# A change to a kernel

A Trainium2 kernel in raw Bass. Each change is traced through the code before it is run; then its result is given, and at the end why.

## The inputs

From the reference program:

~~~python
kernel_name = 'mk_perceiver_d1_seqx_r2_0e7c76'
~~~

The reference program's inputs, by name, type and shape:

~~~text
x: float32 [8, 128, 512]
ctx_1024: float32 [8, 2048, 512]
L0_xattn_wq: float32 [512, 512]
L0_xattn_wk: float32 [512, 512]
L0_xattn_wv: float32 [512, 512]
L0_xattn_wo: float32 [512, 512]
L0_xattn_rel_bias: float32 [32, 16]
L0_attn_ln1_w: float32 [512]
L0_attn_ln2_w: float32 [512]
L0_attn_Wq: float32 [512, 512]
L0_attn_Wk: float32 [512, 512]
L0_attn_Wv: float32 [512, 512]
L0_attn_Wg: float32 [512, 512]
L0_attn_Wo: float32 [512, 512]
L0_attn_gamma: float32 [16]
L0_attn_gn_w: float32 [512]
L0_attn_gn_b: float32 [512]
L0_attn_gate_w: float32 [1408, 512]
L0_attn_up_w: float32 [1408, 512]
L0_attn_down_w: float32 [512, 1408]
L0_ffn_w_router: float32 [512, 8]
L0_ffn_b_router: float32 [8]
L0_ffn_w1: float32 [8, 512, 2048]
L0_ffn_b1: float32 [8, 2048]
L0_ffn_w2: float32 [8, 2048, 512]
L0_ffn_b2: float32 [8, 512]
~~~

## The kernel

This version passes the check below. Parts that the changes do not touch are left out, as marked.

~~~python
from contextlib import ExitStack
import concourse.bass as bass
from concourse import mybir
F32 = mybir.dt.float32
F32R = mybir.dt.float32r
I32 = mybir.dt.int32
U32 = mybir.dt.uint32
ALU = mybir.AluOpType
ACT = mybir.ActivationFunctionType
AX = mybir.AxisListType
P = 128
B, T, D = 8, 128, 512
# ... lines 13 to 18 left out
C = SRC // CS
# ... lines 20 to 24 left out
E = 8
F = 2048
FT = F // P
Q = FT // 4
MT = B * T // P + E
RING_BANKS = 5
# ... lines 31 to 51 left out
def ring_plan():
    place, user, last, count = {}, {}, {}, 0
    for t in range(STEPS):
# ... lines 55 to 57 left out
        for kind, n in turn:
            if 0 <= n < LAST_T:
                for j in range(HG):
                    at = count % RING_BANKS
                    place[kind, HG * n + j] = at
                    user[kind, HG * n + j] = last.get(at, ("none", 0))
                    last[at] = (kind, HG * n + j)
# ... lines 65 to 73 left out
def attention_phase(nc, env):
    bank = env["bank"]
    ring, misc, kv_bank, o_bank = bank[0:RING_BANKS], bank[5], bank[6], bank[7]
    ident = env["ident"]
    with ExitStack() as ctx:
        def sb(name, shape, dt=F32):
            return ctx.enter_context(nc.sbuf_tensor(name, shape, dt))
        def sem(name):
            return ctx.enter_context(nc.semaphore(name))
        w_hi, w_lo, h_hi, h_lo = env["w_hi"], env["w_lo"], env["h_hi"], env["h_lo"]
        x_res, z, ln1 = env["x_res"], env["z"], env["ln1_sb"]
        r_mv, r_small, r_eps = env["r_mv"], env["r_small"], env["r_eps"]
        wkv_hi, wkv_lo = [w[:].rearrange("p s c n -> p (s c) n") for w in (w_hi, w_lo)]
        ctx_hi, ctx_lo = [h[:].rearrange("p c b t -> p (c b t)").rearrange("p (u c s) -> p u c s", u=2, c=DC)
                          for h in (h_hi, h_lo)]
# ... lines 89 to 92 left out
        bias = x_res[:, 0:4].rearrange("p b d -> p (b d)").rearrange("p (u j w) -> p u j w", u=2, j=HG)
        shift0 = x_res[:, 4:8].rearrange("p b d -> p (b d)").rearrange("p (u j s t) -> p u j s t", u=2, j=HG, s=2)
# ... lines 95 to 117 left out
        normed, turned, copied = sem("normed"), sem("turned"), sem("copied")
# ... lines 119 to 143 left out
        with nc.Block() as block:
            @block.sync
            def _(sp):
# ... lines 147 to 168 left out
                def load_shift0(i):
                    if i < 2:
                        sp.wait_ge(q_mm, B)
                    else:
                        last = (i - 2) // G * C * G + (i - 2) % G
                        sp.wait_ge(shifted, HG * (last + 1))
# ... lines 175 to 184 left out
                sp.dma_start(ident[:], env["ident_in"][:]).then_inc(ident_in, 16)
# ... lines 186 to 197 left out
                for t in range(STEPS):
# ... lines 199 to 222 left out
                    if t == BIAS_FREE:
                        sp.wait_ge(biased, HG * G * B)
                        sp.wait_ge(x_stored, 16 * (1 + B // 2))
                        sp.dma_start(x_res[:, 0:B // 2], env["x_dram"].rearrange("b t d -> t b d")[:, 0:B // 2]
# ... lines 227 to 230 left out
                    if t == SHIFT0_FREE:
                        sp.wait_ge(shifted, HG * (LAST_U + G))
                        sp.wait_ge(x_stored, 16 * B)
                        sp.dma_start(x_res[:, B // 2:B - 1], env["x_dram"].rearrange("b t d -> t b d")[:, B // 2:B - 1]
                                     ).then_inc(res_in[1], 16)
            @block.gpsimd
            def _(pool):
                def low_part(n, i):
                    pool.wait_ge(ctx_hi_done, n * DC + i + 1)
                    pool.tensor_tensor(ctx_lo[:, n % 2, i, :], raw[:, i % 2] if n else ctx0[:, i],
                                       ctx_hi[:, n % 2, i, :].bitcast(F32), ALU.subtract).then_inc(ctx_lo_done, 1)
                def first_shift(i):
                    pool.wait_ge(shift0_in[i % 2], 16 * (i // 2 + 1))
                    pool.wait_ge(shift_out, i + 1)
                    for s in range(2):
                        pool.tensor_tensor(shift0[:, i % 2, :, s, :], shift0[:, i % 2, :, s, :], shift[:, i % G],
                                           ALU.add).then_inc(shift0_done, 1)
                def add_up(u):
# ... lines 249 to 252 left out
                    if c == 0:
                        if b:
                            pool.wait_ge(total_mm, (b - 1) * G + g + 1)
                        pool.tensor_tensor(total[:, g], parts[0], parts[1], ALU.add).then_inc(add_step, 1)
                        parts = parts[2:]
                    for i, part in enumerate(parts):
                        pool.wait_ge(add_step, adds_done(u) - len(parts) + i)
                        pool.tensor_tensor(total[:, g], total[:, g], part, ALU.add).then_inc(add_step, 1)
# ... lines 261 to 274 left out
            def _(act):
                def high_part(n, i):
# ... lines 277 to 282 left out
                    act.activation(ctx_hi[:, n % 2, i, :], raw[:, i % 2] if n else ctx0[:, i], ACT.Copy
                                   ).then_inc(ctx_hi_done, 1)
                def keep_k(t):
# ... lines 286 to 291 left out
                    act.activation(k[:, n % C, g, :], kv_bank[:], ACT.Copy).then_inc(kv_out, 1)
                def keep_v(t):
# ... lines 294 to 297 left out
                    act.activation(v[:, n % (C + 1), g, :], (o_bank if t < LAG else kv_bank)[:], ACT.Copy
# ... lines 299 to 303 left out
                def keep_query(b):
                    act.wait_ge(q_mm, b + 1)
                    act.activation(q_home[b], misc[:].rearrange("p (g t) -> p g t", g=G), ACT.Copy).then_inc(q_done, 1)
                def high_weights(i):
                    act.wait_ge(wv_in if i else wk_in, 16)
                    for c in range(i * DC, (i + 1) * DC):
                        act.activation(wkv_hi[:, c, :], w_raw[:, c, :], ACT.Copy).then_inc(w_hi_done, 1)
                def keep_shift(i):
# ... lines 312 to 315 left out
                    act.activation(shift[:, g], misc[:].rearrange("p (j t) -> p j t", j=HG), ACT.Copy
# ... lines 317 to 323 left out
                def high_h(b):
                    act.wait_ge(turned, B + b + 1)
                    for c in range(DC):
                        cp = act.activation(h_hi[:, c, b, :], ring[b % RING_BANKS][:, c * T:(c + 1) * T], ACT.Copy,
# ... lines 328 to 333 left out
                for t in range(STEPS):
# ... lines 335 to 351 left out
                    if 0 <= t - RK_STEP < DC:
                        act.wait_ge(rk_in, 16)
                        act.wait_ge(kv_mm, 2 * LAST_T)
                        act.activation(w_hi[:, 0, t - RK_STEP, :], rk_raw[:, t - RK_STEP, :], ACT.Copy
# ... lines 356 to 362 left out
            def _(dve):
                def shift_scores(u):
# ... lines 365 to 373 left out
                    for j in range(HG):
# ... lines 375 to 377 left out
                        if c == 0:
                            i0 = 2
                            dve.tensor_tensor(pT[:, u % 2, j, 0:2], sc[:, 0:2], shift0[:, g % 2, j], ALU.add)
                        dve.tensor_tensor(pT[:, u % 2, j, i0:], sc[:, i0:],
                                          shift[:, g, j].unsqueeze(1).broadcast_to([P, ST - i0, T]), ALU.add
                                          ).then_inc(shifted, 1)
                def maxima(a):
                    m, g = divmod(a, G)
                    b, c = divmod(m, C)
                    for j in range(HG):
# ... lines 388 to 390 left out
                        if c == 0:
# ... lines 392 to 394 left out
                            dve.tensor_tensor(sc[:, 0:BW], sc[:, 0:BW], bias[:, i % 2, j, :], ALU.add
# ... lines 396 to 408 left out
                def divide(b):
                    dve.wait_ge(o_mm, (b + 1) * C * G)
                    dve.wait_ge(rinv_done, (b + 1) * G)
                    dve.tensor_tensor(aT[:], o_bank[:].rearrange("p (g t) -> p g t", g=G), aT[:], ALU.mult
                                      ).then_inc(o_done, 1)
                def residual(b):
                    dve.wait_ge(wo_mm, b + 1)
                    dve.wait_ge(x_in, 16 * (b + 1))
                    dve.tensor_tensor(x_row[:] if b < B - 1 else x_res[:, b, :], misc[:], x_row[:], ALU.add
                                      ).then_inc(x_done, 1)
                def moment(b):
# ... lines 420 to 423 left out
                    dve.bn_stats(stats[:, b, :], x_res[:, b, :]).then_inc(moments, 1)
                    dve.wait_ge(moments, MOMENT_AT[b])
                    dve.bn_aggr(r_mv[:, b, :], stats[:, b, :]).then_inc(moments, 1)
                def scales(part, first):
# ... lines 428 to 431 left out
                    dve.tensor_tensor(r_small[:, 4, part], r_small[:, 1, part], r_small[:, 1, part], ALU.mult
                                      ).then_inc(moments, 1)
                    dve.wait_ge(moments, n + 2)
                    dve.tensor_tensor(r_small[:, 2, part], r_small[:, 4, part], r_mv[:, part, 1], ALU.mult
                                      ).then_inc(moments, 1)
                def scales_end(part, first):
# ... lines 438 to 441 left out
                    dve.tensor_tensor(r_small[:, 6, part], r_small[:, 1, part], r_small[:, 5, part], ALU.mult
                                      ).then_inc(moments, 1)
                    dve.wait_ge(moments, n + 5)
                def normalise(b):
                    dve.tensor_scalar(normal[:, b, :], x_res[:, b, :], r_mv[:, b, 0:1], r_small[:, 6, b:b + 1],
                                      ALU.subtract, ALU.mult).then_inc(normed, 1)
                def low_h(b):
                    dve.wait_ge(h_hi_done, b + 1)
                    for c in range(DC):
                        lo = dve.scalar_tensor_tensor(out=h_lo[:, c, b, :], in0=ring[b % RING_BANKS][:, c * T:(c + 1) * T],
                                                      scalar=ln1[:, c:c + 1], in1=h_hi[:, c, b, :].bitcast(F32),
                                                      op0=ALU.mult, op1=ALU.subtract)
                    lo.then_inc(h_lo_done, 1)
                def low_weights(i):
                    for c in range(i * DC, (i + 1) * DC):
                        dve.wait_ge(w_hi_done, c + 1)
                        dve.tensor_tensor(wkv_lo[:, c, :], w_raw[:, c, :], wkv_hi[:, c, :].bitcast(F32), ALU.subtract
# ... lines 459 to 473 left out
                dve.tensor_scalar(table, misc[0:H, 0:BL], eps[0:H, 1:2], None, ALU.subtract).then_inc(table_done, 1)
# ... lines 475 to 477 left out
                for b in range(B):
                    dve.tensor_scalar(xs[:, b, :], xs[:, b, :], mv[:, b, 0:1], std[:, 1, b:b + 1], ALU.subtract, ALU.mult
                                      ).then_inc(normed, 1)
                for b in range(B):
                    dve.wait_ge(turned, b + 1)
                    dve.tensor_copy(xT[b // 4][:, b % 4], ring[b % RING_BANKS][:].rearrange("p (c t) -> p c t", c=DC)
                                    ).then_inc(copied, 1)
                for t in range(STEPS):
# ... lines 486 to 501 left out
                    if 0 <= t - RK_STEP - 1 < DC:
                        c = t - RK_STEP - 1
                        dve.wait_ge(w_hi_done, 2 * DC + c + 1)
                        dve.tensor_tensor(w_lo[:, 0, c, :], rk_raw[:, c, :], w_hi[:, 0, c, :].bitcast(F32), ALU.subtract
# ... lines 506 to 530 left out
            def _(pe):
# ... lines 532 to 559 left out
                def scores(a):
# ... lines 561 to 567 left out
                    if a == 0:
                        pe.wait_ge(copied, B)
# ... lines 570 to 612 left out
                def spread(i):
# ... lines 614 to 621 left out
                    for j in range(HG):
                        h = HG * g + j
                        mm = pe.transpose(misc[:, j * T:(j + 1) * T], mneg[:, h:h + 1].broadcast_to([P, P]), ident[:])
# ... lines 625 to 638 left out
                def turn_x():
                    pe.wait_ge(ident_in, 32)
                    for b in range(B):
                        pe.wait_ge(normed, b + 1)
                        if b >= RING_BANKS:
                            pe.wait_ge(copied, b - RING_BANKS + 1)
                        for c in range(DC):
                            mm = pe.transpose(ring[b % RING_BANKS][:, c * T:(c + 1) * T], xs[:, b, c * P:(c + 1) * P],
                                              ident[:])
                        mm.then_inc(turned, 1)
                def turn_h(b):
# ... lines 650 to 654 left out
                    for c in range(DC):
                        mm = pe.transpose(ring[b % RING_BANKS][:, c * T:(c + 1) * T], normal[:, b, c * P:(c + 1) * P],
                                          ident[:])
                    mm.then_inc(turned, 1)
                def query(b):
# ... lines 660 to 664 left out
                    pe.wait_ge(copied, b + 1)
# ... lines 666 to 710 left out
def retention_phase(nc, env):
    bank, ident, x_res, z = env["bank"], env["ident"], env["x_res"], env["z"]
# ... lines 713 to 715 left out
    SLOT = {name: i % 2 for i, (name, _) in enumerate(WEIGHTS)}
    NTH = {name: i for i, (name, _) in enumerate(WEIGHTS)}
    with ExitStack() as ctx:
        def sb(name, shape, dt=F32):
            return ctx.enter_context(nc.sbuf_tensor(name, shape, dt))
        def sem(name):
            return ctx.enter_context(nc.semaphore(name))
        h_hi, h_lo, w_hi, w_lo = env["h_hi"], env["h_lo"], env["w_hi"], env["w_lo"]
# ... lines 724 to 744 left out
        v_step = sem("r_v_step")
# ... lines 746 to 748 left out
        s_mm, p_done, y_mm, y_out = sem("r_s_mm"), sem("r_p_done"), sem("r_y_mm"), sem("r_y_out")
# ... lines 750 to 752 left out
        y_hi_done, y_lo_done = sem("r_y_hi"), sem("r_y_lo")
# ... lines 754 to 759 left out
        with nc.Block() as block:
            @block.sync
            def _(sp):
                for i, (name, src) in enumerate(WEIGHTS):
# ... lines 764 to 769 left out
            def _(pool):
                pool.dma_start(ahead[:], env["ahead_in"]).then_inc(c_in, 16)
                pool.dma_start(causal[:], env["causal_in"]).then_inc(c_in, 16)
                pool.dma_start(gam[:], env["gamma"].unsqueeze(0).broadcast_to([P, H])).then_inc(c_in, 16)
# ... lines 774 to 777 left out
            def _(act):
                def weights(name):
# ... lines 780 to 782 left out
                    for c in range(DC):
                        act.activation(w_hi[:, SLOT[name], c, :], w_raw[:, SLOT[name], c, :], ACT.Copy
                                       ).then_inc(w_hi_done, 1)
                weights("rq")
                act.wait_ge(v_step, 1)
# ... lines 788 to 790 left out
                act.wait_ge(v_step, 3)
# ... lines 792 to 795 left out
                for b in range(B):
# ... lines 797 to 802 left out
                    act.activation(yT[:, :, b, :], bank[6 + b % 2][:].rearrange("p (g t) -> p g t", g=G), ACT.Copy
                                   ).then_inc(y_out, 1)
# ... lines 805 to 810 left out
                for b in range(B):
                    act.wait_ge(gated, b + 1)
                    act.activation(h_hi[:, :, b, :], yT[:, :, b, :], ACT.Copy).then_inc(y_hi_done, 1)
# ... lines 814 to 820 left out
            def _(dve):
                count = [0]
                def step(ins):
                    count[0] += 1
                    ins.then_inc(v_step, 1)
                    dve.wait_ge(v_step, count[0])
                def weights(name):
                    for c in range(DC):
                        dve.wait_ge(w_hi_done, (NTH[name] - 1) * DC + c + 1)
                        dve.tensor_tensor(w_lo[:, SLOT[name], c, :], w_raw[:, SLOT[name], c, :],
                                          w_hi[:, SLOT[name], c, :].bitcast(F32), ALU.subtract).then_inc(w_lo_done, 1)
# ... lines 832 to 840 left out
                def decays():
                    dve.wait_ge(c_in, 96)
                    dve.tensor_scalar(gtmp[:, 0, :], gam[:], 0.0, None, ALU.min)
                    step(dve.scalar_tensor_tensor(out=gtmp[:, 1, :], in0=gam[:], scalar=-1.0, in1=gam[:], op0=ALU.mult,
                                                  op1=ALU.max))
                    dve.wait_ge(a_step, 2)
                    step(dve.tensor_tensor(gtmp[:, 1, :], gtmp[:, 0, :], gtmp[:, 3, :], ALU.subtract))
                    for h in range(H):
                        st = dve.tensor_scalar(decay[:, h, :], ahead[:], gtmp[:, 1, h:h + 1], None, ALU.mult)
                    step(st)
                for n, job in enumerate(jobs):
# ... lines 852 to 860 left out
                    if LAST_JOB["rk"] + 1 <= n < LAST_JOB["rk"] + 1 + B:
                        b = n - LAST_JOB["rk"] - 1
                        dve.tensor_scalar(z[:, b, :], x_res[:, b, :], mv[:, b, 0:1], small[:, 1, b:b + 1],
                                          ALU.subtract, ALU.mult)
                weights("ro")
                dve.wait_ge(a_step, 3)
                step(dve.tensor_tensor(decay[:], decay[:], causal[:].unsqueeze(1).broadcast_to([P, H, T]),
                                       ALU.mult))
                def weigh(b):
# ... lines 870 to 872 left out
                    for j in range(HG):
                        dve.tensor_tensor(pT[:, b % 2, j], bank[j][:].rearrange("p (g t) -> p g t", g=G),
                                          decay_of[:, j], ALU.mult).then_inc(p_done, 1)
                def pair_stats(b):
                    dve.wait_ge(y_out, b + 1)
# ... lines 878 to 891 left out
                step(dve.tensor_tensor(rows[:, 0, :], pmv[:, :, 0], bank[0][:, 0:G * B], ALU.subtract))
                step(dve.tensor_tensor(rows[:, 1, :], rows[:, 0, :], rows[:, 0, :], ALU.mult))
                step(dve.tensor_tensor(rows[:, 6, :], rows[:, 1, :], pmv[:, :, 1], ALU.add))
                moment = count[0]
                dve.wait_ge(a_step, 4)
                step(dve.reciprocal(rows[:, 3, :], rows[:, 2, :]))
                step(dve.tensor_tensor(rows[:, 4, :].rearrange("p (b g) -> p b g", g=G),
                                       rows[:, 3, :].rearrange("p (b g) -> p b g", g=G),
                                       gnw[:].unsqueeze(1).broadcast_to([P, B, G]), ALU.mult))
                step(dve.tensor_tensor(rows[:, 0, :], rows[:, 4, :], bank[0][:, 0:G * B], ALU.mult))
                step(dve.tensor_tensor(rows[:, 5, :].rearrange("p (b g) -> p b g", g=G),
                                       gnb[:].unsqueeze(1).broadcast_to([P, B, G]),
                                       rows[:, 0, :].rearrange("p (b g) -> p b g", g=G), ALU.subtract))
                assert moment == MOMENT, moment
                dve.wait_ge(gate_done, B)
                def gate(b):
                    for g in range(G):
                        m = b * G + g
                        sc = dve.tensor_scalar(yT[:, g, b, :], yT[:, g, b, :], rows[:, 4, m:m + 1],
                                               rows[:, 5, m:m + 1], ALU.mult, ALU.add)
                    sc.then_inc(scaled, 1)
                    dve.wait_ge(scaled, b + 1)
                    dve.tensor_tensor(yT[:, :, b, :], yT[:, :, b, :], gT[:, :, b, :], ALU.mult).then_inc(gated, 1)
                def gate_lo(b):
                    dve.wait_ge(y_hi_done, b + 1)
                    dve.tensor_tensor(h_lo[:, :, b, :], yT[:, :, b, :], h_hi[:, :, b, :].bitcast(F32), ALU.subtract
                                      ).then_inc(y_lo_done, 1)
                def keep(b):
                    dve.wait_ge(o_mm, b + 1)
                    dve.tensor_tensor(z[:, b, :], bank[2 + b % 2][:], z[:, b, :], ALU.add).then_inc(o_out, 1)
                    dve.wait_ge(o_out, b + 1)
                    dve.tensor_tensor(x_res[:, b, :], x_res[:, b, :], z[:, b, :], ALU.add)
# ... lines 924 to 932 left out
            def _(pe):
                def project(n, name, g, f):
# ... lines 935 to 941 left out
                    for i, (hs, ws) in enumerate(((h_hi, w_hi), (h_hi, w_lo), (h_lo, w_hi))):
# ... lines 943 to 959 left out
                def mix(b):
                    pe.wait_ge(p_done, (b + 1) * HG)
                    if b >= 2:
                        pe.wait_ge(y_out, b - 1)
# ... lines 964 to 969 left out
                for n, job in enumerate(jobs):
# ... lines 971 to 978 left out
                pe.wait_ge(v_step, MOMENT)
                pe.matmul(bank[1][:, 0:G * B], blk[:], rows[:, 6, :], start=True, stop=True).then_inc(var_mm, 1)
                for b in range(B):
                    pe.wait_ge(y_lo_done, b + 1)
                    if b >= 2:
                        pe.wait_ge(o_out, b - 1)
                    for i, (ys, ws) in enumerate(((h_hi, w_hi), (h_hi, w_lo), (h_lo, w_hi))):
# ... lines 986 to 989 left out
def glu_phase(nc, env):
    bank, ident, x_res, z = env["bank"], env["ident"], env["x_res"], env["z"]
# ... lines 992 to 996 left out
    with ExitStack() as ctx:
        def sb(name, shape, dt=F32):
            return ctx.enter_context(nc.sbuf_tensor(name, shape, dt))
        def sem(name):
            return ctx.enter_context(nc.semaphore(name))
# ... lines 1002 to 1033 left out
        normed, flipped, copied, logit_mm = sem("f_normed"), sem("f_turned"), sem("f_copied"), sem("f_logit_mm")
        with nc.Block() as block:
            @block.sync
            def _(sp):
                sp.dma_start(ln2[:], env["ln2"]).then_inc(ln2_in, 16)
                sp.dma_start(wr[:], env["w_router"].rearrange("(c p) e -> p c e", p=P)).then_inc(ln2_in, 16)
                for k, (i0, i1) in enumerate(PIECES):
                    for j, name in enumerate(("gate", "up")):
# ... lines 1042 to 1053 left out
                for n, at, size in ROUTE_INPUTS:
                    rows = env[n] if n == "before_in" else env[n].unsqueeze(0).broadcast_to([P, size])
                    sp.dma_start(arena[:, at:at + size], rows).then_inc(env["route_in"], 16)
# ... lines 1057 to 1063 left out
            def _(act):
                def weights(n):
                    i = n % IT
                    if n < IT:
                        for k, piece in enumerate(PIECES):
# ... lines 1069 to 1072 left out
                    for j in range(2):
                        cp = act.activation(gu_hi[:, n % 2, j], raw[:, j, :, i * P:(i + 1) * P], ACT.Copy)
                    cp.then_inc(gu_hi_done, 1)
                def tokens(half):
# ... lines 1077 to 1079 left out
                    for b in range(half * HALF, (half + 1) * HALF):
                        act.wait_ge(turned, b + 1)
                        for c in range(DC):
                            cp = act.activation(hT_hi[:, c, b % HALF * T:(b % HALF + 1) * T],
                                                bank[b % 2][:, c * T:(c + 1) * T], ACT.Copy, scale=ln2[:, c:c + 1])
# ... lines 1085 to 1088 left out
                for half in range(2):
# ... lines 1090 to 1094 left out
                    for i in range(IT):
# ... lines 1096 to 1104 left out
                        if half == 0:
                            act.wait_ge(down_in[i % RING], (i // RING + 1) * 16)
                            act.activation(down_hi[:, i, :], down[:, i % RING, :], ACT.Copy).then_inc(down_hi_done, 1)
                        act.wait_ge(prod_done, n + 1)
                        act.activation(aT_hi[:, i, :], prod[:, n % 2, :], ACT.Copy).then_inc(a_hi_done, 1)
# ... lines 1110 to 1112 left out
            def _(dve):
# ... lines 1114 to 1116 left out
                for b in range(B):
                    dve.tensor_scalar(z[:, b, :], z[:, b, :], scale[:, b:b + 1], None, ALU.mult).then_inc(scaled, 1)
                def weights(n):
                    i = n % IT
                    dve.wait_ge(gu_hi_done, n + 1)
                    for j in range(2):
                        sub = dve.tensor_tensor(gu_lo[:, n % 2, j], raw[:, j, :, i * P:(i + 1) * P],
                                                gu_hi[:, n % 2, j].bitcast(F32), ALU.subtract)
                    sub.then_inc(gu_lo_done, 1)
                def tokens(b):
                    dve.wait_ge(h_hi_done, b + 1)
                    for c in range(DC):
                        cols = slice(b % HALF * T, (b % HALF + 1) * T)
                        sub = dve.scalar_tensor_tensor(out=hT_lo[:, c, cols], in0=bank[b % 2][:, c * T:(c + 1) * T],
                                                       scalar=ln2[:, c:c + 1], in1=hT_hi[:, c, cols].bitcast(F32),
                                                       op0=ALU.mult, op1=ALU.subtract)
                    sub.then_inc(h_lo_done, 1)
                def narrowed(b):
                    dve.wait_ge(down_mm, b + 1)
                    dve.tensor_tensor(x_res[:, b, :], bank[6 + b % 2][:], x_res[:, b, :], ALU.add).then_inc(down_out, 1)
                def moment(b):
                    dve.wait_ge(down_out, b + 1)
                    dve.bn_stats(stats[:, b, :], x_res[:, b, :]).then_inc(moment_step, 1)
# ... lines 1140 to 1146 left out
                def normal(b):
                    dve.tensor_scalar(z[:, b, :], x_res[:, b, :], mv[:, b, 0:1], small[:, 1, b:b + 1],
                                      ALU.subtract, ALU.mult).then_inc(normed, 1)
                def keep_turned(b):
# ... lines 1151 to 1153 left out
                    dve.tensor_copy(xnT, bank[0][:].rearrange("p (c t) -> p c t", c=DC)).then_inc(copied, 1)
                for half in range(2):
# ... lines 1156 to 1167 left out
                    for i in range(IT):
# ... lines 1169 to 1181 left out
                        if half == 0:
                            dve.wait_ge(down_hi_done, i + 1)
                            dve.tensor_tensor(down_lo[:, i, :], down[:, i % RING, :], down_hi[:, i, :].bitcast(F32),
                                              ALU.subtract).then_inc(down_lo_done, 1)
                        dve.wait_ge(silu_done, n + 1)
                        dve.tensor_tensor(prod[:, n % 2, :], bank[4 + n % 2][:], prod[:, n % 2, :], ALU.mult
                                          ).then_inc(prod_done, 1)
                        dve.wait_ge(a_hi_done, n + 1)
                        dve.tensor_tensor(aT_lo[:, i, :], prod[:, n % 2, :], aT_hi[:, i, :].bitcast(F32),
                                          ALU.subtract).then_inc(a_lo_done, 1)
# ... lines 1192 to 1198 left out
            def _(pe):
                def turn(b):
# ... lines 1201 to 1203 left out
                    for c in range(DC):
                        mm = pe.transpose(bank[b % 2][:, c * T:(c + 1) * T], z[:, b, c * P:(c + 1) * P], ident[:])
                    mm.then_inc(turned, 1)
                def narrow(b):
# ... lines 1208 to 1210 left out
                    for i in range(IT):
# ... lines 1212 to 1218 left out
                        for k, (a, w) in enumerate(((aT_hi, down_hi[:]), (aT_lo, down_hi[:]), (aT_hi, down_lo[:]))):
# ... lines 1220 to 1222 left out
                def flip(b):
                    pe.wait_ge(normed, b + 1)
                    if b:
                        pe.wait_ge(copied, b)
                    for c in range(DC):
                        mm = pe.transpose(bank[0][:, c * T:(c + 1) * T], z[:, b, c * P:(c + 1) * P], ident[:])
                    mm.then_inc(flipped, 1)
                def logits(b):
                    pe.wait_ge(copied, b + 1)
# ... lines 1232 to 1239 left out
                for half in range(2):
                    pe.wait_ge(h_lo_done, (half + 1) * HALF)
                    for i in range(IT):
# ... lines 1243 to 1246 left out
                        for j in range(2):
                            for k, (w, h) in enumerate(((gu_hi, hT_hi), (gu_lo, hT_hi), (gu_hi, hT_lo))):
# ... lines 1249 to 1270 left out
ROUTE_INPUTS = (("before_in", 4096, P), ("iota_in", 4224, P), ("b_router", 4480, E), ("index_in", 4488, E),
# ... lines 1272 to 1283 left out
def load_b2(sp, env, e, s):
    sp.dma_start(env["b2_sb"][:, s, :], env["b2"][bass.ds(e, 1), :].broadcast_to([P, D])).then_inc(env["b2_in"][s], 16)
def expert_phase(nc, env):
    bank, ident, x_res = env["bank"], env["ident"], env["x_res"]
# ... lines 1288 to 1291 left out
    with ExitStack() as ctx:
        def sb(name, shape, dt=F32):
            return ctx.enter_context(nc.sbuf_tensor(name, shape, dt))
        def sem(name):
            return ctx.enter_context(nc.semaphore(name))
# ... lines 1297 to 1301 left out
        h_hi = sb("hslotT_hi", [P, FT, P], F32R)
        h_lo = sb("hslotT_lo", [P, FT, P], F32R)
        y = sb("y", [P, D])
        def part(at, size):
            return arena[:, at:at + size]
        def by_token(at):
            return part(at, B * E).rearrange("p (b e) -> p b e", b=B)
        before, iota, br, index, starts, tiles, lower = [part(at, size) for _, at, size in ROUTE_INPUTS]
        lower = lower.rearrange("p (e f) -> p e f", e=E)
        ones = part(4352, P)
        spot = part(4608, B * P).rearrange("p (b t) -> p b t", b=B)
        logit, hit, mine, pos = [by_token(5632 + i * B * E) for i in range(4)]
        top, first, slot_f, count, ntile, base, upto = [part(5888 + i * E, E) for i in range(7)]
        over = part(5952, E * E).rearrange("p (e f) -> p e f", e=E)
# ... lines 1316 to 1333 stand in the diff
            @block.sync
            def _(sp):
                def load_second(k, s, e):
                    for q in range(Q):
                        sp.wait_ge(w2_lo_done, k * Q - Q + q + 1)
                        load_w2(sp, env, e, q)
                    load_b2(sp, env, e, s)
                def rows(k):
                    sp.dma_start(xs[:], env["xs_dram"][bass.ds(k * P, P), :]).then_inc(xs_in, 16)
# ... lines 1343 to 1348 stand in the diff
                load_b2(sp, env, 0, 0)
                sp.wait_ge(x_out, 16 * B)
                rows(1)
                sp.wait_ge(v_step, ROUTED)
                sp.wait_ge(turned, 1)
                e = expert_of(sp, env, 1)
                load_w1(sp, env, e, 1)
                load_b1(sp, env, e, 1)
                load_second(1, 1, e)
                last = last_pair(sp)
                with sp.Fori(1, last + 1) as i:
                    for s in range(2):
                        k = i * 2 + s
                        e = expert_of(sp, env, k)
                        sp.wait_ge(up_mm, k * Q - Q)
                        load_w1(sp, env, e, s)
                        sp.wait_ge(down_mm, k - 1)
                        load_b1(sp, env, e, s)
                        rows(k)
                        store(k - 2, s, y_out[s])
                        load_second(k, s, e)
# ... lines 1370 to 1376 stand in the diff
                sp.wait_ge(stored, 16 * B)
            @block.gpsimd
            def _(pool):
                pool.memset(ones, 1.0).then_inc(ones_set, 1)
                pool.wait_ge(v_step, SLOTS)
                for b in range(B):
# ... lines 1383 to 1393 stand in the diff
                    for q in range(Q):
                        if q == 0 and (not isinstance(k, int) or k):
                            act.wait_ge(down_mm, k)
                        act.wait_ge(w2_in[q], k * 16 + 16)
                        for j in range(4 * q, 4 * q + 4):
                            cp = act.activation(w2_hi[:, j, :], w2[:, j, :], ACT.Copy)
                        cp.then_inc(w2_hi_done, 1)
                        if q == 0:
                            act.wait_ge(w1_in[s], (i + 1) * 32)
                        act.wait_ge(up_mm, k * Q + q + 1)
                        if not (isinstance(k, int) and k == 0 and q < 2):
                            act.wait_ge(h_lo_done, k * Q + q - 1)
                        for j in range(4 * q, 4 * q + 4):
                            ge = act.activation(h[:, q % 2, j % 4, :], bank[1 + q][:, j % 4 * P:(j % 4 + 1) * P],
                                                ACT.Gelu, bias=b1[:, s, j:j + 1])
                        ge.then_inc(gelu_done, 1)
                        act.wait_ge(gelu_done, k * Q + q + 1)
# ... lines 1411 to 1419 stand in the diff
                def step(ins):
                    steps[0] += 1
                    ins.then_inc(v_step, 1)
                    dve.wait_ge(v_step, steps[0])
                def all_tokens(row):
                    return row.unsqueeze(1).broadcast_to([P, B, E])
                def route():
                    dve.wait_ge(env["route_in"], 16 * len(ROUTE_INPUTS))
                    step(dve.tensor_tensor(logit, bank[1][:, 0:B * E].rearrange("p (b e) -> p b e", b=B), all_tokens(br),
                                           ALU.add))
                    step(dve.tensor_reduce(top, logit, AX.X, ALU.max))
                    step(dve.tensor_tensor(hit, logit, top.unsqueeze(2).broadcast_to([P, B, E]), ALU.is_lt))
                    step(dve.scalar_tensor_tensor(out=hit, in0=hit, scalar=float(E), in1=all_tokens(index), op0=ALU.mult,
                                                  op1=ALU.add))
                    step(dve.tensor_reduce(first, hit, AX.X, ALU.min))
                    step(dve.tensor_tensor(mine, all_tokens(index), first.unsqueeze(2).broadcast_to([P, B, E]),
                                           ALU.is_equal))
                    assert steps[0] == MINE
                    dve.wait_ge(rank_mm, 1)
                    step(dve.tensor_copy(count, bank[3][:, 0:E]))
                    step(dve.tensor_tensor(over, count.unsqueeze(2).broadcast_to([P, E, E]),
                                           starts.unsqueeze(1).broadcast_to([P, E, E]), ALU.is_gt))
                    step(dve.tensor_reduce(ntile, over, AX.X, ALU.add))
                    step(dve.tensor_scalar(ntile[:, 0:1], ntile[:, 0:1], 1.0, None, ALU.max))
                    step(dve.tensor_tensor(over, lower, ntile.unsqueeze(1).broadcast_to([P, E, E]), ALU.mult))
                    step(dve.tensor_reduce(base, over, AX.X, ALU.add))
                    dve.wait_ge(rank_mm, 2)
                    step(dve.tensor_tensor(pos, bank[2][:, 0:B * E].rearrange("p (b e) -> p b e", b=B),
                                           all_tokens(base), ALU.add))
                    step(dve.tensor_tensor(pos, pos, mine, ALU.mult))
                    step(dve.tensor_reduce(slot_f, pos, AX.X, ALU.add))
                    for b in range(B):
                        dve.tensor_scalar(spot[:, b, :], iota, slot_f[:, b:b + 1], None, ALU.is_equal
                                          ).then_inc(spot_done, 1)
                        if b == 0:
                            step(dve.tensor_copy(slot_u[:], slot_f))
                    step(dve.scalar_tensor_tensor(out=upto, in0=ntile, scalar=float(P), in1=base, op0=ALU.mult, op1=ALU.add))
                    assert steps[0] == SLOTS, steps
                    step(dve.tensor_scalar(te[:, 0:1], upto[:, E - 1:E], 1.0 / P, 1.0, ALU.mult, ALU.subtract))
                    step(dve.tensor_copy(last_tile[:], te[:, 0:1]))
                    step(dve.tensor_scalar(env["last_pair"][:], last_tile[:], 1, None, ALU.logical_shift_right))
                    step(dve.tensor_tensor(past, tiles.unsqueeze(2).broadcast_to([P, MT, E]),
                                           upto.unsqueeze(1).broadcast_to([P, MT, E]), ALU.is_ge))
# ... lines 1463 to 1468 stand in the diff
                    dve.tensor_copy(xT[:], bank[0][:].rearrange("p (c t) -> p c t", c=DC)).then_inc(copied, 1)
                def tile(k):
                    for q in range(Q):
                        fours = slice(4 * q, 4 * q + 4)
                        dve.wait_ge(w2_hi_done, k * Q + q + 1)
                        for j in range(4 * q, 4 * q + 4):
                            sub = dve.tensor_tensor(w2_lo[:, j, :], w2[:, j, :], w2_hi[:, j, :].bitcast(F32),
                                                    ALU.subtract)
                        sub.then_inc(w2_lo_done, 1)
                        dve.wait_ge(h_hi_done, k * Q + q + 1)
                        dve.tensor_tensor(h_lo[:, fours, :], h[:, q % 2], h_hi[:, fours, :].bitcast(F32),
                                          ALU.subtract).then_inc(h_lo_done, 1)
                def finish(k, s, i):
                    dve.wait_ge(down_mm, k + 1)
                    dve.wait_ge(b2_in[s], (i + 1) * 16)
                    if not isinstance(k, int) or k:
                        dve.wait_ge(y_out[1 - s], (i + s) * 16)
                    dve.tensor_tensor(y[:], bank[5 + s][:], b2[:, s, :], ALU.add).then_inc(y_done, 1)
                route()
                turn(0)
                for s in range(2):
# ... lines 1490 to 1503 stand in the diff
                    pe.wait_ge(xs_in, k * 16)
                    pe.wait_ge(copied, k)
                    for c in range(DC):
                        mm = pe.transpose(bank[0][:, c * P:(c + 1) * P], xs[:, c * P:(c + 1) * P], ident[:])
                    mm.then_inc(turned, 1)
                def widen(k, s, i):
                    pe.wait_ge(copied, k + 1)
                    pe.wait_ge(w1_in[s], (i + 1) * 32)
# ... lines 1512 to 1519 left out
                def narrow(k, s):
                    if not isinstance(k, int) or k > 1:
                        pe.wait_ge(y_done, k - 1)
                    for j in range(FT):
# ... lines 1524 to 1526 left out
                        for n, (a, w) in enumerate(((h_hi, w2_hi), (h_lo, w2_hi), (h_hi, w2_lo))):
# ... lines 1528 to 1534 left out
                def ranks():
                    pe.wait_ge(ones_set, 1)
                    pe.wait_ge(v_step, MINE)
# ... lines 1538 to 1541 left out
                    for b in range(B - 1):
                        mm = pe.matmul(bank[2][:, (b + 1) * E:B * E], ones,
                                       mine[:, b, :].unsqueeze(1).broadcast_to([P, B - 1 - b, E]), start=False,
                                       stop=(b == B - 2))
                    mm.then_inc(rank_mm, 1)
                def pick_first():
                    for c in range(DC):
                        for b in range(B):
                            if c == 0:
                                pe.wait_ge(spot_done, b + 1)
                            mm = pe.matmul(bank[0][:, c * P:(c + 1) * P], xn[:, b, c * P:(c + 1) * P], spot[:, b, :],
                                           start=(b == 0), stop=(b == B - 1))
                    mm.then_inc(turned, 1)
                ranks()
# ... lines 1556 to 1564 stand in the diff
    env["table_dram"] = nc.dram_tensor("bias_table", [H, BL], F32).ap()
    env["q_dram"] = nc.dram_tensor("q_scratch", [B, P, G, T], F32).ap()
    env["x_dram"] = nc.dram_tensor("x_scratch", [B, T, D], F32).ap()
    env["xs_dram"] = nc.dram_tensor("slots", [(MT + 1) * P, D], F32).ap()
    env["ctxT"] = ins["ctxT"].rearrange("b (c p) s -> b p c s", p=P)
    with ExitStack() as ctx:
        env["bank"] = [ctx.enter_context(nc.psum_tensor(f"bank{i}", [P, 512], F32)) for i in range(8)]
        env["ident"] = ctx.enter_context(nc.sbuf_tensor("ident", [P, P], F32))
        env["x_res"] = ctx.enter_context(nc.sbuf_tensor("x_res", [P, B, D], F32))
# ... lines 1574 to 1577 left out
        env["route_in"] = ctx.enter_context(nc.semaphore("f_route_in"))
        for name, n in (("w1_in", 2), ("w2_in", Q), ("b2_in", 2)):
            env[name] = [ctx.enter_context(nc.semaphore(f"e_{name}{i}")) for i in range(n)]
        with ExitStack() as layer:
            env["z_rms"] = layer.enter_context(nc.sbuf_tensor("z_rms", [P, 2, B], F32))
            with ExitStack() as shared:
                for name in ("w_hi", "w_lo"):
                    env[name] = shared.enter_context(nc.sbuf_tensor(name, [P, 2, DC, D], F32R))
                for name in ("h_hi", "h_lo"):
# ... lines 1587 to 1594 left out
        env["last_pair"] = ctx.enter_context(nc.sbuf_tensor("last_pair", [P, 1], I32))
# ... lines 1596 to 1598 left out
def bucket_of(rel):
    import math
    import numpy as np
    half, exact, far = NB // 2, NB // 4, 128
    dist = np.maximum(np.abs(rel), 1).astype(np.float32)
    steps = np.log(dist / np.float32(exact)) / np.float32(math.log(far / exact)) * np.float32(half - exact)
    large = np.minimum(exact + steps.astype(np.int32), half - 1)
    return (rel > 0) * half + np.where(np.abs(rel) < exact, np.abs(rel), large)
def constants():
    import numpy as np
    head = np.arange(P) // DH
    return {
        "ident_in": np.eye(P, dtype=np.float32),
        "onehot_in": (bucket_of(BL - T - np.arange(BL))[None, :] == np.arange(NB)[:, None]).astype(np.float32),
        "blk_in": (head[:, None] == head[None, :]).astype(np.float32) / np.float32(DH),
        "ahead_in": np.maximum(np.arange(T)[None, :] - np.arange(T)[:, None], 0).astype(np.float32),
        "causal_in": (np.arange(T)[None, :] >= np.arange(T)[:, None]).astype(np.float32),
        "before_in": (np.arange(T)[:, None] < np.arange(T)[None, :]).astype(np.float32),
        "index_in": np.arange(E, dtype=np.float32),
# ... lines 1618 to 1623 stand in the diff
    import numpy as np
    import concourse.bacc as bacc
    from concourse.bass_utils import run_bass_kernel_spmd
    arrays = {
        "x": inputs["x"],
        "ctxT": np.concatenate([inputs["ctx_1024"][:, BW - 1::-1], inputs["ctx_1024"][:, BW:]], axis=1).transpose(0, 2, 1),
        "wq": inputs["L0_xattn_wq"], "wk": inputs["L0_xattn_wk"],
        "wv": inputs["L0_xattn_wv"], "wo": inputs["L0_xattn_wo"],
        "rel_bias": inputs["L0_xattn_rel_bias"],
# ... lines 1633 to 1636 left out
        "ln1": inputs["L0_attn_ln1_w"].reshape(DC, P).T, "ln2": inputs["L0_attn_ln2_w"].reshape(DC, P).T,
        "gn_w": inputs["L0_attn_gn_w"].reshape(G, P).T, "gn_b": inputs["L0_attn_gn_b"].reshape(G, P).T,
        "w_router": inputs["L0_ffn_w_router"], "b_router": inputs["L0_ffn_b_router"],
        "w1": inputs["L0_ffn_w1"], "b1": inputs["L0_ffn_b1"].reshape(E, FT, P).transpose(0, 2, 1),
# ... lines 1641 to 1643 left out
    arrays = {k: np.ascontiguousarray(v) for k, v in arrays.items()}
    nc = bacc.Bacc("TRN2", target_bir_lowering=False, num_devices=1)
    ins = {k: nc.dram_tensor(k, v.shape, mybir.dt.from_np(v.dtype), kind="ExternalInput").ap()
# ... lines 1647 to 1650 left out
~~~

## The check

Each version is built for the chip and then run in the instruction-level simulator with its race detector on. The run must end, and the outputs must be finite and agree with the reference within bounds. A version can fail by a data race, a semaphore race, a deadlock, NaN or inf, wrong values, a read of memory that it has not written, or a refusal by the build. The simulator fills memory that was never written with NaN and refuses most reads of bytes that still belong to an earlier tile.

## Change 1, to the kernel above

~~~diff
--- before.py
+++ after.py
@@ -1316,18 +1316,28 @@
         past = part(6016, MT * E).rearrange("p (m e) -> p m e", m=MT)
         te = part(6144, MT)
         last_tile = sb("last_tile", [P, 1], I32)
+        slot_k = sb("slot_k", [P, B], F32)
+        last_slot = sb("last_slot", [P, 2], F32)
+        early = sb("early", [P, B], F32)
+        own_row = sb("own_row", [P, 1], F32)
+        marker = sb("marker", [P, 1], F32)
+        found_at = h_hi[:, 0:B, :]
+        y_hi, y_lo = [h_lo[:, 4 * i:4 * i + 4, :].rearrange("p j t -> p (j t)") for i in range(2)]
+        out_bank = [1, 2, 3, 4, 5, 1, 2, 3]
         v_step, ones_set, rank_mm, spot_done, x_out = (sem("f_v_step"), sem("f_ones"), sem("f_rank_mm"),
                                                        sem("f_spot"), sem("f_x_out"))
-        MINE, SLOTS, ROUTED = 6, 17, 24
+        MINE, SLOTS, ROUTED = 6, 17, 29
         back = w1[0].rearrange("p c n -> p (c n)")[:, 0:B * D].rearrange("p (b d) -> p b d", b=B)
         xs_in = sem("e_xs_in")
         y_out = [sem(f"e_y_out{i}") for i in range(2)]
-        last_out = sem("e_last_out")
+        spread_mm, found, y_hi_done, y_lo_done, out_mm = (sem("e_spread_mm"), sem("e_found"), sem("e_y_hi"),
+                                                          sem("e_y_lo"), sem("e_out_mm"))
         w2_hi_done, w2_lo_done, h_hi_done, h_lo_done = sem("e_w2_hi"), sem("e_w2_lo"), sem("e_h_hi"), sem("e_h_lo")
         turned, copied, up_mm, gelu_done = sem("e_turned"), sem("e_copied"), sem("e_up_mm"), sem("e_gelu")
         down_mm, y_done = sem("e_down_mm"), sem("e_y_done")
         sum_done, stored = sem("e_sum"), sem("e_stored")
-        back_in = [sem(f"e_back_in{b}") for b in range(B)]
+        back_in = [sem(f"e_back_in{i}") for i in range(2)]
+        back_added, rows_stored = sem("e_back_added"), sem("e_rows_stored")
         def last_pair(engine):
             return engine.value_load(env["last_pair"][0:1, 0:1], min_val=B * T // P // 2 - 1, max_val=MT // 2 - 1)
         with nc.Block() as block:
@@ -1343,6 +1353,7 @@
                 def store(k, s, out):
                     sp.wait_ge(y_done, k + 1)
                     sp.dma_start(env["xs_dram"][bass.ds(k * P, P), :], y[:]).then_inc(out, 16)
+                sp.dma_start(own_row[:], env["own_row_in"]).then_inc(env["route_in"], 16)
                 load_b1(sp, env, 0, 0)
                 for q in range(Q):
                     load_w2(sp, env, 0, q)
@@ -1370,7 +1381,8 @@
                 sp.wait_ge(down_mm, last * 2 + 1)
                 rows(last * 2 + 2)
                 store(last * 2, 0, y_out[0])
-                store(last * 2 + 1, 1, last_out)
+                sp.wait_ge(y_out[0], last * 16 + 16)
+                sp.dma_start(marker[:], env["own_row_in"]).then_inc(rows_stored, 16)
                 for b in range(B):
                     sp.wait_ge(sum_done, b + 1)
                     sp.dma_start(env["out"][b], x_res[:, b, :]).then_inc(stored, 16)
@@ -1383,11 +1395,18 @@
                     pool.indirect_dma_start(out=env["xs_dram"][:, :],
                                             out_offset=bass.IndirectOffsetOnAxis(ap=slot_u[:, b:b + 1], axis=0),
                                             in_=xn[:, b, :], in_offset=None).then_inc(x_out, 16)
-                pool.wait_ge(last_out, 16)
+                pool.wait_ge(v_step, ROUTED)
+                pool.wait_ge(rows_stored, 16)
                 for b in range(B):
                     pool.indirect_dma_start(out=back[:, b, :], out_offset=None, in_=env["xs_dram"][:, :],
                                             in_offset=bass.IndirectOffsetOnAxis(ap=slot_u[:, b:b + 1], axis=0)
-                                            ).then_inc(back_in[b], 16)
+                                            ).then_inc(back_in[b // (B // 2)], 16)
+                for b in range(B):
+                    pool.wait_ge(back_in[b // (B // 2)], 16 * (B // 2))
+                    pool.tensor_scalar(back[:, b, :], back[:, b, :], early[:, b:b + 1], None, ALU.mult
+                                       ).then_inc(back_added, 1)
+                    pool.wait_ge(back_added, 2 * b + 1)
+                    pool.tensor_tensor(x_res[:, b, :], x_res[:, b, :], back[:, b, :], ALU.add).then_inc(back_added, 1)
             @block.scalar
             def _(act):
                 def tile(k, s, i):
@@ -1411,9 +1430,12 @@
                         act.activation(h_hi[:, 4 * q:4 * q + 4, :], h[:, q % 2], ACT.Copy).then_inc(h_hi_done, 1)
                 tile(0, 0, 0)
                 tile(1, 1, 0)
-                with act.Fori(1, last_pair(act) + 1) as i:
+                last = last_pair(act)
+                with act.Fori(1, last + 1) as i:
                     for s in range(2):
                         tile(i * 2 + s, s, i)
+                act.wait_ge(y_done, last * 2 + 2)
+                act.activation(y_hi, y[:], ACT.Copy).then_inc(y_hi_done, 1)
             @block.vector
             def _(dve):
                 steps = [0]
@@ -1463,6 +1485,12 @@
                     step(dve.tensor_reduce(te, past, AX.X, ALU.add))
                     step(dve.tensor_scalar(te, te, float(E - 1), None, ALU.min))
                     step(dve.tensor_copy(tile_expert[:], te))
+                    step(dve.tensor_copy(slot_k[:], slot_f))
+                    step(dve.tensor_copy(last_slot[:, 0:1], env["last_pair"][:]))
+                    step(dve.tensor_scalar(last_slot[:, 0:1], last_slot[:, 0:1], 2.0 * P, float(P), ALU.mult, ALU.add))
+                    step(dve.tensor_scalar(early[:], slot_k[:], last_slot[:, 0:1], None, ALU.is_lt))
+                    dve.wait_ge(env["route_in"], 16 * len(ROUTE_INPUTS) + 16)
+                    step(dve.tensor_tensor(last_slot[:, 1:2], last_slot[:, 0:1], own_row[:], ALU.add))
                     assert steps[0] == ROUTED, steps
                 def turn(k):
                     dve.wait_ge(turned, k + 1)
@@ -1490,14 +1518,22 @@
                     tile(s)
                     turn(s + 1)
                     finish(s, s, 0)
-                with dve.Fori(1, last_pair(dve) + 1) as i:
+                last = last_pair(dve)
+                with dve.Fori(1, last + 1) as i:
                     for s in range(2):
                         tile(i * 2 + s)
                         turn(i * 2 + s + 1)
                         finish(i * 2 + s, s, i)
+                dve.wait_ge(spread_mm, 2)
+                for i, at in enumerate((7, 0)):
+                    dve.tensor_scalar(found_at[:, 4 * i:4 * i + 4, :], bank[at][:].rearrange("p (b t) -> p b t", b=4),
+                                      last_slot[:, 1:2], None, ALU.is_equal).then_inc(found, 1)
+                dve.wait_ge(y_hi_done, 1)
+                dve.tensor_tensor(y_lo, y[:], y_hi.bitcast(F32), ALU.subtract).then_inc(y_lo_done, 1)
                 for b in range(B):
-                    dve.wait_ge(back_in[b], 16)
-                    dve.tensor_tensor(x_res[:, b, :], x_res[:, b, :], back[:, b, :], ALU.add).then_inc(sum_done, 1)
+                    dve.wait_ge(out_mm, b + 1)
+                    dve.wait_ge(back_added, 2 * b + 2)
+                    dve.tensor_tensor(x_res[:, b, :], bank[out_bank[b]][:], x_res[:, b, :], ALU.add).then_inc(sum_done, 1)
             @block.tensor
             def _(pe):
                 def turn(k):
@@ -1556,9 +1592,24 @@
                 pick_first()
                 tile(0, 0, 0)
                 tile(1, 1, 0)
-                with pe.Fori(1, last_pair(pe) + 1) as i:
+                last = last_pair(pe)
+                with pe.Fori(1, last + 1) as i:
                     for s in range(2):
                         tile(i * 2 + s, s, i)
+                pe.wait_ge(copied, last * 2 + 3)
+                for i, at in enumerate((7, 0)):
+                    for b in range(4):
+                        mm = pe.transpose(bank[at][:, b * T:(b + 1) * T],
+                                          slot_k[:, 4 * i + b:4 * i + b + 1].broadcast_to([P, P]), ident[:])
+                    mm.then_inc(spread_mm, 1)
+                pe.wait_ge(y_lo_done, 1)
+                for b in range(B):
+                    pe.wait_ge(found, b // 4 + 1)
+                    if b >= 5:
+                        pe.wait_ge(sum_done, b - 4)
+                    for i, part_of in enumerate((y_hi, y_lo)):
+                        mm = pe.matmul(bank[out_bank[b]][:], found_at[:, b, :], part_of, start=(i == 0), stop=(i == 1))
+                    mm.then_inc(out_mm, 1)
 def build(nc, ins, out):
     env = dict(ins)
     env["out"] = out
@@ -1618,6 +1669,7 @@
         "starts_in": np.arange(E, dtype=np.float32) * P,
         "tiles_in": np.arange(MT, dtype=np.float32) * P,
         "iota_in": np.arange(P, dtype=np.float32),
+        "own_row_in": np.arange(P, dtype=np.float32).reshape(P, 1),
         "lower_in": ((np.arange(E)[None, :] < np.arange(E)[:, None]) * P).astype(np.float32).reshape(-1),
     }
 def kernel(**inputs):
~~~

### Trace

1. The hunks in order.
- Declarations: small tiles `slot_k`, `last_slot`, `early`, `own_row` and `marker`; views `found_at` of `h_hi` and `y_hi`, `y_lo` of `h_lo`; `out_bank`; `ROUTED` 24 to 29; new semaphores, with `back_in` cut from 8 to 2.
- SP start: a DMA into `own_row` that increments `env["route_in"]`.
- SP end: the store of tile 2·last+1 becomes a wait on `y_out[0]` and a DMA into `marker`.
- Pool: waits on `v_step` and `rows_stored`, grouped gathers, a multiply by `early`, an add into `x_res`.
- ACT tail: `y_hi`.
- DVE: five steps in `route`; a tail with `found_at`, `y_lo` and sums from PSUM.
- PE tail: transposes into banks 7 and 0, matmuls into `out_bank`.
- Constants: `own_row_in`.

2. Step count. The added steps are the copy to `slot_k`, the copy to `last_slot`, its scaling, `early`, and the add of `own_row`: five, 24+5=29. The assertion holds. Semaphores: seven are added (five in the tuple plus `back_added` and `rows_stored`); `last_out` and six of `back_in` go. The net is zero. The new tiles hold under 100 bytes per partition.

3. Meaning of the cut. With last=3, `last_slot` is 3·256+128=896, the first row of tile 7 = 2·last+1. `early` is 1 for slots below 896. Tokens in tile 7 gather their scattered input row, and multiplying by 0 drops it. `last_slot[:, 1:2]` is 896+p. The transpose of the broadcast column gives bank[at][p, t] = slot of token t, so `found_at[p, b, t]` is 1 where token t of block b sits in row p. The matmul yields out[t, d] = y[row, d]. `y_hi` plus `y_lo` restores the fp32 value. The values agree.

4. Could padding rows be NaN and spoil the product with 0? The old gather never fetched padding rows, while this matmul contracts over all 128. The fill of `xs_dram` does not stand in the printed lines. The passing code already loads whole tiles with `rows(k)`, including never-scattered rows, under a check that rejects unwritten reads. That suggests a fill in a left-out part, but it is not shown. Some risk stays.

5. Gather against stores. With last=3, `y_out[0]` receives tiles 0, 2, 4, 6: 64 = last·16+16. For `y_out[1]`, `finish(6, 0, 3)` waits for 48, which covers tiles 1, 3, 5, and the store of tile 6 waits for that `y_done`. SP then issues `marker`, and Pool waits for `rows_stored` at 16. Every stored row has landed before the gathers read it.

6. `back` lies in `w1[0]`. Does tile 6 still read it? The store of tile 6 follows `y_done` 7, hence `down_mm` 7, so PE has finished tile 6. Tile 7 uses `w1[1]`. This closes by `dve.wait_ge(down_mm, k + 1)`.

7. Reuse of `h_lo` and `h_hi`. ACT waits for `y_done` at 8, which follows `down_mm` 8, and then writes `y_hi`. DVE writes `found_at` after its own `finish(7)`, so after `down_mm` 8 as well. PE reads after `y_lo_done` and `found`. DVE reads `y` after `y_hi_done`, which itself depends on `y_done` 8. Nothing overwrites `y` afterwards, and the last store of it, tile 6, was awaited in `finish(7)` through `y_out[0]` at 64.

8. Banks. Bank 0: PE waits for `copied` at 9, the turn of tile 8. Bank 7 has no printed user in this phase. Banks 1 to 5 were read by ACT's Gelu and by `finish(6)`, both ahead of `y_lo_done`. For b=5, bank 1 again, PE waits for `sum_done` 1; b=6 needs 2; b=7 needs 3. These match the users b=0, 1, 2. No two engines meet in one bank.

9. Pool tail. The four DMAs of a group share a semaphore, but the wait is for the full 64. `back_added` reaches 2b+1 after the scaling and 2b+2 after the add, and DVE waits for 2b+2 before touching `x_res[:, b, :]`. All these increments come from one FIFO engine. The order PE, DVE, Pool has no cycle: PE needs `y_lo_done`, DVE needs `spread_mm` and `y_hi_done`, and both are issued earlier.

10. Who else counts on `route_in`? In the GLU phase SP issues n = `len(ROUTE_INPUTS)` DMAs, each with `.then_inc(env["route_in"], 16)`. DVE's first statement in `route()` is `dve.wait_ge(env["route_in"], 16 * len(ROUTE_INPUTS))`, meant as "all n have landed". Before the change nothing printed beyond those n incremented it, so 16·n was the full count.

11. Now SP issues `sp.dma_start(own_row[:], env["own_row_in"]).then_inc(env["route_in"], 16)` near the start of its stream, before any printed wait in that stream that depends on DVE. Nothing orders it after DVE's first wait. The total becomes 16·n+16, while the first wait still asks for 16·n.

12. Example: n−1 route inputs have landed, 16·(n−1); `own_row` lands, +16; the wait for 16·n passes with one input, such as `index`, outstanding. The Trainium skill's DMA page says of exactly this arithmetic that two DMAs in flight sharing one semaphore let a wait pass before the earlier one has landed, and that completion is not FIFO per issuing engine. Being older on SP's queue is therefore no guard.

13. Does the phase boundary close it? The block ends between the phases, but issue and engine completion are not DMA completion, and no printed line of the GLU phase waits on `route_in`. The tails at lines 1057 to 1063 and 1192 to 1198 are left out; a wait there could order it. The existence of the wait in `route()` suggests it is the first. The later wait for 16·n+16 guards only `own_row`, long after `br`, `index` and `starts` have been used.

14. Weighing. The arithmetic, banks, buffer reuse and tail order hold. The main fault is the shared `route_in`: the wait for 16·n can be met by the increments of a different DMA, and those increments are not ordered with it. It arises at the start of the expert phase, before every other new access. The secondary risk is unfilled padding rows entering the contraction as NaN. The forecast is a semaphore race; a pass would need an unseen wait or a boundary that settles the route DMAs.

Verdict before the run: it fails with a semaphore race (chance of passing: 35 in 100).

### Result

The version failed with a semaphore race.

~~~text
SemaphoreRace: DVE (I-20617) waits for semaphore $100 f_route_in >= 112, which can be met by SP (I-18382) (incremented it to 16), SP (I-18383) (incremented it to 32), SP (I-18384) (incremented it to 48), SP (I-18385) (incremented it to 64), SP (I-18386) (incremented it to 80), SP (I-18387) (incremented it to 96), SP (I-18388) (incremented it to 112) and also by SP (I-18383) (incremented it to 32), SP (I-18384) (incremented it to 48), SP (I-18385) (incremented it to 64), SP (I-18386) (incremented it to 80), SP (I-18387) (incremented it to 96), SP (I-18388) (incremented it to 112), SP (I-19977) (incremented it to 128): on hardware the wait may pass after either.
~~~

## Trying a fix

Step 11 found it. DVE waits for `f_route_in` >= 112, seven route DMAs at 16; SP (I-19977), the `own_row` DMA, makes 128 and can replace SP (I-18382). A repair must order it after that wait; behind `x_out` it is, without another semaphore.

~~~diff
--- before.py
+++ after.py
@@ -1354,5 +1354,4 @@
                     sp.wait_ge(y_done, k + 1)
                     sp.dma_start(env["xs_dram"][bass.ds(k * P, P), :], y[:]).then_inc(out, 16)
-                sp.dma_start(own_row[:], env["own_row_in"]).then_inc(env["route_in"], 16)
                 load_b1(sp, env, 0, 0)
                 for q in range(Q):
@@ -1360,4 +1359,5 @@
                 load_b2(sp, env, 0, 0)
                 sp.wait_ge(x_out, 16 * B)
+                sp.dma_start(own_row[:], env["own_row_in"]).then_inc(env["route_in"], 16)
                 rows(1)
                 sp.wait_ge(v_step, ROUTED)
~~~

Pool's scatters wait for `SLOTS` = 17, which DVE reaches after its wait for 112, so the moved increment comes later than that wait. The wait for 128 then counts all eight DMAs. SP issues the load before it waits for `ROUTED`, and the scatters need only step 17, so no cycle forms. No semaphore or space is added. Unfilled padding rows or a fault in the new tail could still show, which keeps some doubt. Chance of passing: 80 in 100.

The patched version passed the check.

The run confirms the cause, and the patch cures the fault; the patched version was not run on a chip. The cause's "A repair must order it after that wait" is too strong: a separate semaphore would also do, and so would issuing the `own_row` DMA only after the seven route DMAs have landed. The patch gives up an overlap: step `ROUTED` needs `own_row`, now issued behind `x_out`, so DVE reaches `turn(0)` only after all eight scatters have landed. That is more order than the count needs.

## Why change 1 failed

The deciding rule is in the message and on the Trainium skill's DMA page: two DMAs in flight on one semaphore can fill each other's count, and completion is not FIFO per issuing engine. In the passing kernel the first wait in `route()` was exact, since no printed increment beyond the route inputs existed. By that page a chip could read a route input before it landed; not run.

The trace in hindsight. The forecast was right. Steps 10 to 12 decided it, and they hold. The message's own alternative leaves out the first route DMA, where step 12 took `index` as its example; the arithmetic is the same.

Step 13 rested on left-out tails of the GLU phase; the message settles that no wait there, and no phase boundary, orders the route DMAs before the wait in `route()`. Step 4's padding-row doubt rested on an unprinted fill. The patched version keeps the same contraction over all 128 rows and passed with finite outputs within bounds, so no NaN from padding rows reached the outputs in the simulator; that settles nothing about a chip.

To carry over. When a change adds a DMA to an existing semaphore, find every wait on that semaphore, not only the one raised to the new total, and check that the new DMA is issued after each lower wait has passed, or after the increments which that wait counts have landed.
